# A change to a kernel

A Trainium2 kernel in Tile for eight cores. Each change is traced through the code before it is run; then its result is given, and at the end why.

## The inputs

From the reference program:

~~~python
kernel_name = 'mk_decoder_preln_d1_seqx_r4_b06325'
~~~

The reference program's inputs, by name, type and shape, before any split over the cores:

~~~text
x: bfloat16 [2, 512, 1024]
ctx_4096: bfloat16 [2, 1024, 1024]
L0_attn_Wq: bfloat16 [1024, 1024]
L0_attn_Wk: bfloat16 [1024, 1024]
L0_attn_Wv: bfloat16 [1024, 1024]
L0_attn_Wo: bfloat16 [1024, 1024]
L0_xattn_x1_scale: bfloat16 [1]
L0_xattn_x1_zp: bfloat16 [1]
L0_xattn_x2_scale: bfloat16 [1]
L0_xattn_x2_zp: bfloat16 [1]
L0_ffn_gate_w: bfloat16 [2752, 1024]
L0_ffn_up_w: bfloat16 [2752, 1024]
L0_ffn_down_w: bfloat16 [1024, 2752]
L0_ffn_gate_a: bfloat16 [16, 1024]
L0_ffn_gate_b: bfloat16 [2752, 16]
L0_ffn_up_a: bfloat16 [16, 1024]
L0_ffn_up_b: bfloat16 [2752, 16]
L0_ffn_down_a: bfloat16 [16, 2752]
L0_ffn_down_b: bfloat16 [1024, 16]
~~~

## The kernel

This version passes the check below.

~~~python
import math
import numpy as np
import concourse.bass as bass
import concourse.tile as tile
from concourse import mybir
from concourse.libnrt import ArmIdentity, get_dma_mask_from_physical
F32 = mybir.dt.float32
BF = mybir.dt.bfloat16
U8 = mybir.dt.uint8
ALU = mybir.AluOpType
ACTF = mybir.ActivationFunctionType
AX = mybir.AxisListType
GROUPS = [list(range(8))]
EPS = 1e-5
SHIFT = 34.0
LIMIT = 71.0
LOW = 16.0
SCALE = 1.0 / math.sqrt(32.0)
HT = [(128 * t, 128) for t in range(9)] + [(1152, 96), (1248, 128)]
ORDER = [*range(9), 10, 9]
def input_shard_spec():
    hg = ("core_b", "hbm")
    return {
        "x": ("core_a", None, None),
        "ctx_4096": ("core_a", None, None),
        "L0_attn_Wq": (hg, None),
        "L0_attn_Wk": (hg, None),
        "L0_attn_Wv": (hg, None),
        "L0_ffn_gate_w": ("hbm", None),
        "L0_ffn_up_w": ("hbm", None),
        "L0_ffn_down_w": (None, "hbm"),
        "L0_ffn_gate_b": ("hbm", None),
        "L0_ffn_up_b": ("hbm", None),
        "L0_ffn_down_a": (None, "hbm"),
    }
ARMS = 128
PHYSICAL = {ArmIdentity(k, n=ARMS).logical: k for k in range(ARMS)}
def _route(arm, rank):
    k = PHYSICAL[arm.logical - arm.logical % 8 + rank]
    return ArmIdentity(k, n=ARMS).pa, get_dma_mask_from_physical(int(arm), k)
def _tables():
    inv = 1.0 / 10000.0 ** (np.arange(0, 32, 2, dtype=np.float64) / 32)
    fr = np.arange(512, dtype=np.float64)[:, None] * inv[None, :]
    emb = np.concatenate([fr, fr], axis=-1)
    cos = np.tile(np.cos(emb).T, (4, 1)).astype(np.float32)
    sin = np.tile(np.sin(emb).T, (4, 1)).astype(np.float32)
    rotT = np.zeros((128, 128), np.float32)
    for h in range(4):
        for j in range(16):
            rotT[32 * h + 16 + j, 32 * h + j] = -1.0
            rotT[32 * h + j, 32 * h + 16 + j] = 1.0
    return (
        np.concatenate([cos, sin], axis=1).astype(mybir.dt.np(BF)),
        np.concatenate([rotT, np.eye(128, dtype=np.float32)], axis=1).astype(mybir.dt.np(BF)),
    )
def kernel(tc, ins, outs):
    nc = tc.nc
    out = outs[0]
    x, ctx = ins["x"], ins["ctx_4096"]
    cs_np, ri_np = _tables()
    cs_tab = nc.inline_tensor(cs_np, name="cs_tab")
    ri_tab = nc.inline_tensor(ri_np, name="ri_tab")
    ENG = mybir.EngineType
    with (
        tc.sbuf_pool(name="keep", bufs=1) as keep,
        tc.psum_pool(name="ps", bufs=2) as ps,
        tc.manual_schedule(engines={ENG.PE, ENG.Activation, ENG.SP, ENG.DVE}),
    ):
        pid_pe = nc.tensor.partition_id()
        woT = keep.tile([128, 8, 1024], BF, name="woT")
        cq = keep.tile([128, 8, 1024], BF, name="cq")
        gT = keep.tile([128, 8, 1376], BF, name="gT")
        uT = keep.tile([128, 8, 1376], BF, name="uT")
        dT = keep.tile([128, 11, 1024], BF, name="dT")
        aT = keep.tile([128, 8, 128], BF, name="aT")
        daT = keep.tile([128, 11, 128], BF, name="daT")
        bT = keep.tile([128, 1376], BF, name="bT")
        dbT = keep.tile([128, 1024], BF, name="dbT")
        ri = keep.tile([128, 256], BF, name="ri")
        rotT, ident = ri[:, 0:128], ri[:, 128:256]
        ones = keep.tile([128, 32], BF, name="ones")
        blk = keep.tile([128, 128], BF, name="blk")
        epst = keep.tile([128, 1], F32, name="epst")
        shift = keep.tile([128, 1], F32, name="shift")
        xown = keep.tile([128, 1024], BF, name="xown")
        qsc = keep.tile([128, 4], F32, name="qsc")
        qscb = keep.tile([128, 4], BF, name="qscb")
        att = tc.sbuf_pool(name="att", bufs=1)
        with (
            att as ap,
        ):
            tabs = ap.tile([128, 1024], BF, name="tabs")
            xr = ap.tile([128, 4, 1024], BF, name="xr")
            xnT = ap.tile([128, 8, 512], BF, name="xnT")
            wT = {n: ap.tile([128, 8, 256], BF, name="w" + n) for n in "qkv"}
            nc.scalar.preload_act_table_set("natural_log_exp_and_others")
            wz = keep.tile([128, 512], BF, name="wz")
            nc.vector.memset(wz[:], 0.0)
            pid_v = nc.vector.partition_id()
            def warm(n, w=[]):
                if n and not w:
                    w.append(ps.tile([128, 512], F32, name="av", bufs=1))
                for i in range(n):
                    nc.tensor.matmul(w[0][:], lhsT=wz[:, 0:128], rhs=wz[:], start=True, stop=True)
            warm(11)
            for t in range(4):
                nc.sync.dma_start(out=xr[:, t, :], in_=x[0, 128 * t : 128 * t + 128, :])
            nc.gpsimd.dma_start(out=ri[:], in_=ri_tab[:, :])
            for n, lo in (("q", 0), ("k", 0), ("t", 0), ("v", None), ("q", 128), ("k", 128)):
                if n == "t":
                    nc.sync.dma_start(out=tabs[:], in_=cs_tab[:, :])
                    continue
                w = ins["L0_attn_W" + n]
                if lo is None:
                    nc.sync.dma_start_transpose(out=wT[n][:], in_=w[:, :])
                else:
                    nc.sync.dma_start_transpose(
                        out=wT[n][:, :, lo : lo + 128], in_=w[lo : lo + 128, :]
                    )
            nc.vector.memset(ones[:], 1.0)
            nc.vector.memset(blk[:], 0.0)
            for r in range(4):
                nc.vector.memset(blk[32 * r : 32 * r + 32, 32 * r : 32 * r + 32], 1.0)
            nc.vector.memset(epst[:], EPS)
            nc.vector.memset(shift[:], -SHIFT)
            for i, n in enumerate(("x1_scale", "x1_zp", "x2_scale", "x2_zp")):
                nc.gpsimd.dma_start(
                    out=qscb[:, i : i + 1],
                    in_=ins["L0_xattn_" + n][None, :].broadcast_to([128, 1]),
                )
            gbn = keep.tile([128, 11, 128], BF, name="gbn")
            dbn = keep.tile([128, 8, 128], BF, name="dbn")
            send = keep.tile([128, 8, 2, 128], BF, name="send")
            nc.gpsimd.memset(send[:].bitcast(F32), 0.0)
            nc.gpsimd.memset(gbn[:].bitcast(F32), 0.0)
            nc.gpsimd.memset(dbn[:].bitcast(F32), 0.0)
            nc.gpsimd.memset(aT[:].bitcast(F32), 0.0)
            nc.gpsimd.memset(daT[:].bitcast(F32), 0.0)
            for t in range(4):
                nc.sync.dma_start(
                    out=cq[:, 2 * t : 2 * t + 2, :],
                    in_=ctx[0, 256 * t : 256 * t + 256, :].rearrange("(c p) f -> p c f", p=128),
                )
            pid_sp = nc.sync.partition_id()
            nc.sync.dma_start(out=xown[:], in_=x[0, bass.ds((pid_sp % 4) * 128, 128), :])
            nc.sync.dma_start_transpose(out=woT[:], in_=ins["L0_attn_Wo"][:, :])
            gw, uw, dw = (ins[f"L0_ffn_{n}_w"] for n in ("gate", "up", "down"))
            WCH = ((0, 384), (384, 768), (768, 1152), (1152, 1376))
            def load_gu(lo, hi):
                nc.sync.dma_start_transpose(out=gT[:, :, lo:hi], in_=gw[lo:hi, :])
                nc.sync.dma_start_transpose(out=uT[:, :, lo:hi], in_=uw[lo:hi, :])
            load_gu(*WCH[0])
            for off, n in ((0, "gate"), (32, "up")):
                b = ins[f"L0_ffn_{n}_b"]
                nc.gpsimd.dma_start(
                    out=gbn[:, 0:9, off : off + 16],
                    in_=b[0:1152, :].rearrange("(t p) r -> p t r", p=128),
                )
                nc.gpsimd.dma_start(out=gbn[0:96, 9, off : off + 16], in_=b[1152:1248, :])
                nc.gpsimd.dma_start(out=gbn[:, 10, off : off + 16], in_=b[1248:1376, :])
            nc.gpsimd.dma_start(
                out=dbn[:, :, 0:16], in_=ins["L0_ffn_down_b"].rearrange("(t p) r -> p t r", p=128)
            )
            cos, sin = tabs[:, 0:512], tabs[:, 512:1024]
            st = ap.tile([128, 4, 2, 6], F32, name="st")
            mv = ap.tile([128, 4, 2], F32, name="mv")
            rs = ap.tile([128, 4], F32, name="rs")
            qk = {}
            v = ap.tile([128, 4, 256], BF, name="v")
            junk = ap.tile([128, 1024], BF, name="junk")
            sm = ap.tile([128, 2], F32, name="sm")
            def stats1_act(t, i):
                nc.scalar.activation(
                    junk[:], xr[:, t, :], (ACTF.Identity, ACTF.Square)[i], accum_out=sm[:, i : i + 1]
                )
            def stats1_fin(t):
                nc.vector.tensor_scalar(mv[:, t, 0:1], sm[:, 0:1], 1.0 / 1024, None, op0=ALU.mult)
                nc.vector.tensor_tensor(sm[:, 0:1], mv[:, t, 0:1], mv[:, t, 0:1], op=ALU.mult)
                nc.vector.scalar_tensor_tensor(
                    mv[:, t, 1:2], sm[:, 1:2], 1.0 / 1024, sm[:, 0:1], op0=ALU.mult, op1=ALU.subtract
                )
                nc.vector.tensor_scalar(mv[:, t, 1:2], mv[:, t, 1:2], 0.0, None, op0=ALU.max)
            def rstd1(t):
                nc.scalar.activation(rs[:, t : t + 1], mv[:, t, 1:2], ACTF.Ln, bias=epst[:])
                nc.scalar.activation(rs[:, t : t + 1], rs[:, t : t + 1], ACTF.Exp, scale=-0.5)
            def stats1(t):
                for c in range(2):
                    nc.vector.bn_stats(st[:, t, c, :], xr[:, t, 512 * c : 512 * c + 512])
                nc.vector.bn_aggr(mv[:, t, :], st[:, t, :, :])
            xns = {}
            def normed(t):
                xns[t] = ap.tile([128, 1024], BF, name="xn", bufs=4)
                nc.vector.tensor_scalar(
                    xns[t][:], xr[:, t, :], mv[:, t, 0:1], rs[:, t : t + 1], op0=ALU.subtract, op1=ALU.mult
                )
            def flip(t, engines):
                tp = ps.tile([128, 8, 128], BF, name="tp", tag="a")
                for k in range(8):
                    nc.tensor.transpose(tp[:, k, :], xns[t][:, 128 * k : 128 * k + 128], ident)
                sl = slice(128 * t, 128 * t + 128)
                n = 8 // len(engines)
                for i, e in enumerate(engines):
                    kk = slice(n * i, n * i + n)
                    (nc.vector.tensor_copy if e == "v" else nc.scalar.copy)(xnT[:, kk, sl], tp[:, kk, :])
            qk0 = {n: ps.tile([128, 512], F32, name="qk0", tag="s") for n in "qk"}
            def proj0(t):
                for n in "qk":
                    for k in range(8):
                        nc.tensor.matmul(
                            qk0[n][:, 128 * t : 128 * t + 128], lhsT=wT[n][:, k, 0:128],
                            rhs=xnT[:, k, 128 * t : 128 * t + 128], start=(k == 0), stop=(k == 7),
                        )
            def rope(n, g, r, t1):
                t2 = ap.tile([128, 512], BF, name="t2", bufs=2)
                nc.vector.tensor_tensor(t2[:], r, sin, op=ALU.mult)
                o = ap.tile([128, 512], BF, name=f"o{n}{g}")
                nc.vector.tensor_tensor(o[:], t1[:], t2[:], op=ALU.add)
                qk[n, g] = o
            pq = {}
            def lazy(n, part):
                if n not in pq:
                    pq[n] = ps.tile([128, 512], F32, name="pqk", tag="a")
                p = pq[n]
                if part == "rot":
                    raw = ap.tile([128, 512], BF, name="raw", bufs=2)
                    nc.vector.tensor_copy(raw[:], p[:])
                    t1 = ap.tile([128, 512], BF, name="t1", bufs=2)
                    nc.vector.tensor_tensor(t1[:], p[:], cos, op=ALU.mult)
                    nc.tensor.matmul(p[:], lhsT=rotT, rhs=raw[:], start=True, stop=True)
                    rope(n, 1, p[:], t1)
                    return
                for k in range(*part):
                    nc.tensor.matmul(
                        p[:], lhsT=wT[n][:, k, 128:256], rhs=xnT[:, k, :], start=(k == 0), stop=(k == 7)
                    )
            def vproj(t, e=None):
                p = ps.tile([128, 256], F32, name="pv", tag="a")
                for k in range(8):
                    nc.tensor.matmul(
                        p[:], lhsT=xnT[:, k, 128 * t : 128 * t + 128], rhs=wT["v"][:, k, :],
                        start=(k == 0), stop=(k == 7),
                    )
                (nc.scalar.copy if e else nc.vector.tensor_copy)(v[:, t, :], p[:])
            stats1(0)
            stats1_act(1, 0)
            rstd1(0)
            stats1_act(1, 1)
            stats1(2)
            normed(0)
            rstd1(2)
            stats1(3)
            stats1_fin(1)
            rstd1(1)
            flip(0, "s")
            warm(8)
            normed(2)
            normed(1)
            rstd1(3)
            flip(2, "s")
            warm(2)
            normed(3)
            flip(1, "v")
            proj0(0)
            proj0(2)
            flip(3, "sv")
            proj0(1)
            proj0(3)
            r0 = {n: ps.tile([128, 512], F32, name="rot0", tag=t, bufs=1) for n, t in (("q", "av"), ("k", "den"))}
            raw0 = {}
            for n in "qk":
                raw0[n] = ap.tile([128, 512], BF, name="raw", bufs=2)
                nc.scalar.copy(raw0[n][:], qk0[n][:])
            t1 = {}
            for n in "qk":
                t1[n] = ap.tile([128, 512], BF, name="t1", bufs=2)
                nc.vector.tensor_tensor(t1[n][:], qk0[n][:], cos, op=ALU.mult)
                nc.tensor.matmul(r0[n][:], lhsT=rotT, rhs=raw0[n][:], start=True, stop=True)
            rope("q", 0, r0["q"][:], t1["q"])
            rope("k", 0, r0["k"][:], t1["k"])
            vproj(0, nc.scalar)
            vproj(1, nc.scalar)
            nc.vector.tensor_copy(qsc[:], qscb[:])
            inv = keep.tile([128, 2], F32, name="inv")
            nc.vector.reciprocal(inv[:, 0:1], qsc[:, 0:1])
            nc.vector.reciprocal(inv[:, 1:2], qsc[:, 2:3])
            nz = keep.tile([128, 2], F32, name="nz")
            nc.vector.tensor_scalar(nz[:, 0:1], qsc[:, 1:2], -1.0, None, op0=ALU.mult)
            nc.vector.tensor_scalar(nz[:, 1:2], qsc[:, 3:4], -1.0, None, op0=ALU.mult)
            ss = keep.tile([128, 1], F32, name="ss")
            nc.vector.tensor_tensor(ss[:], qsc[:, 0:1], qsc[:, 2:3], op=ALU.mult)
            es, acc = {}, {}
            def score(g, kc, half):
                if half == 0:
                    es[g, kc] = ap.tile([128, 4, 512], BF, name="es", bufs=3)
                s = ps.tile([128, 2, 512], F32, name="s", tag="s")
                for j in range(2):
                    h = 2 * half + j
                    nc.tensor.matmul(
                        s[:, j, :],
                        lhsT=qk["k", g][32 * h : 32 * h + 32, 128 * kc : 128 * kc + 128],
                        rhs=qk["q", g][32 * h : 32 * h + 32, :],
                        start=True, stop=True,
                    )
                nc.scalar.activation(
                    es[g, kc][:, 2 * half : 2 * half + 2, :], s[:], ACTF.Exp, scale=SCALE
                )
            def weigh(g, kc):
                if kc == 0:
                    acc[g] = (
                        ps.tile([128, 512], F32, name="av", bufs=1),
                        ps.tile([128, 512], F32, name="den", bufs=1),
                    )
                av, den = acc[g]
                for h in range(4):
                    nc.tensor.matmul(
                        av[32 * h : 32 * h + 32, :],
                        lhsT=v[:, kc, 128 * g + 32 * h : 128 * g + 32 * h + 32],
                        rhs=es[g, kc][:, h, :], start=(kc == 0), stop=(kc == 3),
                    )
                for h in range(4):
                    nc.tensor.matmul(
                        den[32 * h : 32 * h + 32, :], lhsT=ones[:, 0:32],
                        rhs=es[g, kc][:, h, :], start=(kc == 0), stop=(kc == 3),
                    )
                if kc == 3:
                    if g == 0:
                        rden, num = (ap.tile([128, 512], F32, name=n) for n in ("rden", "num"))
                        nc.vector.tensor_copy(rden[:], den[:])
                        nc.vector.tensor_copy(num[:], av[:])
                        acc[g] = num, rden
            def normalise(g):
                num, den = acc[g]
                if g == 0:
                    rden = den
                    nc.vector.reciprocal(rden[:], den[:])
                else:
                    rden = ap.tile([128, 512], F32, name="rden1")
                    nc.scalar.activation(rden[:], den[:], ACTF.Ln, scale=math.exp(-SHIFT))
                    nc.scalar.activation(rden[:], rden[:], ACTF.Exp, bias=shift[:], scale=-1.0)
                nc.vector.tensor_tensor(
                    send[:, bass.ds((pid_v // 4) * 4, 4), g, :],
                    num[:].rearrange("p (s t) -> p s t", s=4),
                    rden[:].rearrange("p (s t) -> p s t", s=4), op=ALU.mult,
                )
            def filler(n):
                w = ps.tile([128, 512], F32, name="fil", tag="a")
                for i in range(n):
                    nc.tensor.matmul(w[:], lhsT=wz[:, 0:128], rhs=wz[:], start=True, stop=True)
            steps = [(g, kc) for g in range(2) for kc in range(4)]
            n2 = ap.tile([128, 2, 2], F32, name="n2")
            sqs = {}
            def square(n, g):
                sqs[n, g] = ap.tile([128, 512], BF, name="sq", bufs=4)
                nc.vector.tensor_tensor(sqs[n, g][:], qk[n, g][:], qk[n, g][:], op=ALU.mult)
            def norms(n, g):
                p = ps.tile([128, 512], F32, name="nrm", tag="a")
                nc.tensor.matmul(p[:], lhsT=blk[:], rhs=sqs[n, g][:], start=True, stop=True)
                nc.vector.tensor_reduce(n2[:, "qk".index(n), g : g + 1], p[:], axis=AX.X, op=ALU.max)
            kb = ap.tile([128, 2], F32, name="kb")
            kb2 = ap.tile([128, 2], BF, name="kb2")
            def mean_k(g):
                nc.vector.tensor_reduce(kb[:, g : g + 1], qk["k", g][:], axis=AX.X, op=ALU.add)
                nc.vector.scalar_tensor_tensor(
                    kb2[:, g : g + 1], kb[:, g : g + 1], (LIMIT / LOW / 512) ** 2, kb[:, g : g + 1],
                    op0=ALU.mult, op1=ALU.mult,
                )
            unsafe = ap.tile([1, 1], mybir.dt.int32, name="unsafe")
            def verdict():
                p = ps.tile([128, 2], F32, name="pkb", tag="a")
                nc.tensor.matmul(p[:], lhsT=blk[:], rhs=kb2[:], start=True, stop=True)
                b2 = ap.tile([128, 4], F32, name="b2")
                nc.vector.tensor_tensor(b2[:, 0:2], n2[:, 0, :], n2[:, 1, :], op=ALU.mult)
                nc.vector.tensor_tensor(b2[:, 2:4], n2[:, 0, :], p[:], op=ALU.mult)
                ok = ap.tile([128, 4], BF, name="ok")
                nc.vector.tensor_scalar(ok[:], b2[:], (LIMIT / SCALE) ** 2, None, op0=ALU.is_le)
                p = ps.tile([32, 4], F32, name="cnt", tag="a")
                nc.tensor.matmul(p[:], lhsT=ones[:], rhs=ok[:], start=True, stop=True)
                c = ap.tile([1, 1], F32, name="cnt")
                nc.vector.tensor_reduce(c[:], p[0:1, :], axis=AX.X, op=ALU.add)
                nc.vector.tensor_scalar(unsafe[:], c[:], 512.0, None, op0=ALU.is_lt)
            fill = {
                0: [
                    lambda: mean_k(0), lambda: square("q", 0), lambda: square("k", 0),
                    lambda: vproj(2), lambda: lazy("q", (0, 4)),
                ],
                1: [lambda: lazy("q", (4, 8)), lambda: lazy("k", (0, 4))],
                2: [lambda: lazy("q", "rot"), lambda: lazy("k", (4, 8)), lambda: vproj(3)],
                3: [lambda: lazy("k", "rot"), lambda: square("q", 1), lambda: square("k", 1), lambda: norms("q", 0)],
                4: [lambda: norms("k", 0), lambda: norms("q", 1), lambda: mean_k(1)],
                5: [lambda: norms("k", 1), lambda: filler(1)],
                6: [lambda: verdict(), lambda: normalise(0), lambda: filler(1)],
            }
            for i, st_ in enumerate(steps):
                score(*st_, 0)
                score(*st_, 1)
                if i >= 1:
                    weigh(*steps[i - 1])
                for f in fill.get(i, ()):
                    f()
            ENGS = (ENG.PE, ENG.Activation, ENG.DVE)
            bad = nc.values_load(unsafe[0:1, 0:1], engines=ENGS, min_val=0, max_val=1)
            weigh(1, 3)
            normalise(1)
            for case in tc.Switch({e: bad for e in ENGS}, 2):
                if case == 0:
                    continue
                for g in range(2):
                    for h in range(4):
                        hs = slice(32 * h, 32 * h + 32)
                        for qt in range(4):
                            s = ps.tile([128, 512], F32, name="fs", tag="s")
                            nc.tensor.matmul(
                                s[:], lhsT=qk["q", g][hs, 128 * qt : 128 * qt + 128], rhs=qk["k", g][hs, :],
                                start=True, stop=True,
                            )
                            m = ap.tile([128, 2], F32, name="fm", bufs=2)
                            nc.vector.tensor_reduce(m[:, 0:1], s[:], axis=AX.X, op=ALU.max)
                            nc.vector.tensor_scalar(m[:, 0:1], m[:, 0:1], -SCALE, None, op0=ALU.mult)
                            e = ap.tile([128, 512], BF, name="fe", bufs=2)
                            nc.scalar.activation(
                                e[:], s[:], ACTF.Exp, bias=m[:, 0:1], scale=SCALE, accum_out=m[:, 1:2]
                            )
                            nc.vector.reciprocal(m[:, 1:2], m[:, 1:2])
                            nc.vector.tensor_scalar(e[:], e[:], m[:, 1:2], None, op0=ALU.mult)
                            p = ps.tile([128, 4, 128], BF, name="fp", tag="a")
                            for kc in range(4):
                                nc.tensor.transpose(p[:, kc, :], e[:, 128 * kc : 128 * kc + 128], ident)
                            eT = ap.tile([128, 4, 128], BF, name="feT", bufs=2)
                            nc.vector.tensor_copy(eT[:], p[:])
                            o = ps.tile([128, 128], F32, name="fo", tag="av", bufs=1)
                            for kc in range(4):
                                nc.tensor.matmul(
                                    o[hs, :], lhsT=v[:, kc, 128 * g + 32 * h : 128 * g + 32 * h + 32],
                                    rhs=eT[:, kc, :], start=(kc == 0), stop=(kc == 3),
                                )
                            nc.vector.tensor_copy(send[hs, bass.ds((pid_v // 4) * 4 + qt, 1), g, :], o[hs, :][:, None, :])
            for t in range(8):
                u = ap.tile([128, 1024], U8, name="cu", bufs=2)
                nc.gpsimd.tensor_scalar(u[:], cq[:, t, :], inv[:, 1:2], qsc[:, 3:4], op0=ALU.mult, op1=ALU.add)
                nc.gpsimd.tensor_scalar(cq[:, t, :], u[:], 1.0, nz[:, 1:2], op0=ALU.mult, op1=ALU.add)
        with (
            tc.sbuf_pool(name="mid", bufs=1) as mp,
        ):
            recv = keep.tile([128, 8, 256], BF, name="recv")
            with tc.collective(replica_groups=GROUPS, shared_outs=[recv[:]], sems=1) as cc:
                (sem,) = cc.sems
                n = cc.remote_dma_broadcast_einops(
                    recv[:], send[:].rearrange("p s g t -> p s (g t)"), remote_sem=sem,
                    rearrange="R p S f -> S p R f",
                )
                cc.wait_inc(sem, n, acquire=[recv[:]])
            wm = ps.tile([128, 512], F32, name="den", bufs=1)
            def warm2(n):
                for i in range(n):
                    nc.tensor.matmul(wm[:], lhsT=wz[:, 0:128], rhs=wz[:], start=True, stop=True)
            warm2(4)
            at = recv[:].rearrange("p r f -> p (r f)")
            nc.sync.dma_start_transpose(out=aT[:, :, 0:16], in_=ins["L0_ffn_gate_a"][:, :])
            nc.sync.dma_start_transpose(out=aT[:, :, 32:48], in_=ins["L0_ffn_up_a"][:, :])
            for ch in WCH[1:]:
                load_gu(*ch)
            tls = {n: mp.tile([128, 2, 128], BF, name="tl" + n) for n in "om"}
            for n in "om":
                nc.vector.memset(tls[n][:].bitcast(F32), 0.0)
            x1 = mp.tile([128, 1024], F32, name="x1")
            x2 = mp.tile([128, 1024], F32, name="x2")
            st2 = mp.tile([128, 2, 3, 6], F32, name="st2")
            mv2 = mp.tile([128, 2, 2], F32, name="mv2")
            rs2 = mp.tile([128, 2], F32, name="rs2")
            nm2 = mp.tile([128, 2], F32, name="nm2")
            def stat(i, c, src):
                nc.vector.bn_stats(st2[:, i, c, :], src)
            def norm(i, src):
                nc.vector.bn_aggr(mv2[:, i, :], st2[:, i, :, :])
                nc.scalar.activation(rs2[:, i : i + 1], mv2[:, i, 1:2], ACTF.Ln, bias=epst[:])
                nc.scalar.activation(rs2[:, i : i + 1], rs2[:, i : i + 1], ACTF.Exp, scale=-0.5)
                nc.vector.tensor_scalar(nm2[:, i : i + 1], mv2[:, i, 0:1], -1.0, None, op0=ALU.mult)
            CH = ((0, 512, "a"), (512, 256, "a"), (768, 256, "av"))
            xp = []
            for j, (lo, n, tag) in enumerate(CH):
                sl = slice(lo, lo + n)
                o = ps.tile([128, n], F32, name="pm", tag=tag, bufs=2 if tag == "a" else 1)
                xp.append(o)
                nc.tensor.matmul(o[:], lhsT=ident, rhs=xown[:, sl], start=True, stop=False)
                for k in range(8):
                    nc.tensor.matmul(
                        o[:], lhsT=at[:, bass.ds((pid_pe // 4) * 1024 + 128 * k, 128)], rhs=woT[:, k, sl],
                        start=False, stop=(k == 7),
                    )
                stat(0, j, o[:])
            norm(0, x1)
            warm2(14)
            q1 = mp.tile([128, 1024], BF, name="q1")
            rsi = mp.tile([128, 1], F32, name="rsi")
            nc.vector.tensor_tensor(rsi[:], rs2[:, 0:1], inv[:, 0:1], op=ALU.mult)
            bi = mp.tile([128, 1], F32, name="bi")
            nc.vector.scalar_tensor_tensor(
                bi[:], nm2[:, 0:1], rsi[:], qsc[:, 1:2], op0=ALU.mult, op1=ALU.add
            )
            f = mp.tile([128, 1024], U8, name="f")
            nc.vector.tensor_scalar(f[:, 0:512], xp[0][:], rsi[:], bi[:], op0=ALU.mult, op1=ALU.add)
            nc.scalar.activation(f[:, 512:768], xp[1][:], ACTF.Identity, bias=bi[:], scale=rsi[:])
            nc.scalar.activation(f[:, 768:1024], xp[2][:], ACTF.Identity, bias=bi[:], scale=rsi[:])
            nc.vector.tensor_scalar(q1[:, 0:512], f[:, 0:512], 1.0, nz[:, 0:1], op0=ALU.mult, op1=ALU.add)
            nc.vector.tensor_scalar(q1[:, 512:1024], f[:, 512:1024], 1.0, nz[:, 0:1], op0=ALU.mult, op1=ALU.add)
            def transposed(src, dst):
                for c in range(2):
                    p = ps.tile([128, 4, 128], BF, name="ptr", tag="s")
                    for k in range(4):
                        kk = 4 * c + k
                        nc.tensor.transpose(p[:, k, :], src[:, 128 * kk : 128 * kk + 128], ident)
                    if c == 0:
                        nc.vector.tensor_copy(dst[:, 0:4, :], p[:])
                    else:
                        nc.scalar.copy(dst[:, 4:8, :], p[:])
            q1T = mp.tile([128, 8, 128], BF, name="q1T")
            for (lo, n, _), p in zip(CH, xp):
                nc.scalar.copy(x1[:, lo : lo + n], p[:])
            transposed(q1, q1T)
            for j, (lo, n, tag) in enumerate(CH):
                sl = slice(lo, lo + n)
                o = ps.tile([128, n], F32, name="pm", tag=tag, bufs=2 if tag == "a" else 1)
                for k in range(8):
                    nc.tensor.matmul(o[:], lhsT=q1T[:, k, :], rhs=cq[:, k, sl], start=(k == 0), stop=(k == 7))
                nc.vector.scalar_tensor_tensor(x2[:, sl], o[:], ss[:], x1[:, sl], op0=ALU.mult, op1=ALU.add)
                stat(1, j, x2[:, sl])
            norm(1, x2)
            warm2(10)
            h = mp.tile([128, 1024], BF, name="h")
            nc.vector.tensor_tensor(bi[:], nm2[:, 1:2], rs2[:, 1:2], op=ALU.mult)
            nc.vector.tensor_scalar(
                h[:, 0:512], x2[:, 0:512], mv2[:, 1, 0:1], rs2[:, 1:2], op0=ALU.subtract, op1=ALU.mult
            )
            nc.scalar.activation(h[:, 512:1024], x2[:, 512:1024], ACTF.Identity, bias=bi[:], scale=rs2[:, 1:2])
            hT = mp.tile([128, 8, 128], BF, name="hT")
            transposed(h, hT)
            for t0, tag in ((0, "av"), (8, "den")):
                p = ps.tile([128, 8, 128], BF, name="pb", tag=tag, bufs=1)
                for t in range(t0, min(t0 + 8, 11)):
                    lo, n = HT[t]
                    nc.tensor.transpose(p[:, t - t0, 0:n], gbn[0:n, t, :], ident[0:n, 0:n])
                if t0 == 0:
                    nc.vector.tensor_copy(bT[:, 0:1024], p[:].rearrange("p t f -> p (t f)"))
                else:
                    nc.vector.tensor_copy(bT[:, 1024:1152], p[:, 0, :])
                    nc.vector.tensor_copy(bT[:, 1152:1248], p[:, 1, 0:96])
                    nc.vector.tensor_copy(bT[:, 1248:1376], p[:, 2, :])
            tc.keep_in_program_order(nc.scalar.preload_act_table(ACTF.Silu))
            hall = mp.tile([128, 8, 1024], BF, name="hall")
            with tc.collective(replica_groups=GROUPS, shared_outs=[hall[:]], sems=1) as cc:
                (sem,) = cc.sems
                n = cc.remote_dma_broadcast_einops(
                    hall[:], hT[:].rearrange("p k t -> p (k t)"), remote_sem=sem, repeat="R p f -> S p R f",
                )
                cc.wait_inc(sem, n, acquire=[hall[:]])
            nc.sync.dma_start_transpose(out=daT[:, 0:10, 0:16], in_=ins["L0_ffn_down_a"][:, 0:1280])
            nc.sync.dma_start_transpose(out=daT[:, 10:11, 0:16], in_=ins["L0_ffn_down_a"][:, 1248:1376])
            nc.sync.dma_start_transpose(out=dT[:, 0:10, :], in_=dw[:, 0:1280])
            nc.sync.dma_start_transpose(out=dT[:, 10:11, :], in_=dw[:, 1248:1376])
            pall = [mp.tile([128, 512], BF, name=f"pall{c}") for c in range(2)]
            yall = [mp.tile([128, 8, 256], BF, name=f"yall{c}") for c in range(4)]
            for y in yall:
                nc.gpsimd.memset(y[:].bitcast(F32), 0.0)
            def gate_up(hx, name, between=lambda: None):
                hid = mp.tile([128, 11, 128], BF, name="hid" + name)
                tp = ps.tile([128, 128], F32, name="tlp", tag="a")
                for k in range(8):
                    nc.tensor.matmul(tp[:], lhsT=aT[:, k, :], rhs=hx[:, k, :], start=(k == 0), stop=(k == 7))
                tl = tls[name]
                nc.vector.tensor_copy(tl[0:16, 0, :], tp[0:16, :])
                nc.vector.tensor_copy(tl[32:48, 1, :], tp[32:48, :])
                for t0 in range(0, 11, 4):
                    tiles = [HT[t] for t in ORDER[t0 : t0 + 4]]
                    gu = ps.tile([128, 2, 4, 128], F32, name="gu", tag="s")
                    gp, up = gu[:, 0], gu[:, 1]
                    for i, (lo, m) in enumerate(tiles):
                        for w, p, r0 in ((gT, gp, 0), (uT, up, 1)):
                            for k in range(8):
                                nc.tensor.matmul(
                                    p[0:m, i, :], lhsT=w[:, k, lo : lo + m], rhs=hx[:, k, :],
                                    start=(k == 0), stop=False,
                                )
                            nc.tensor.matmul(
                                p[0:m, i, :], lhsT=bT[:, lo : lo + m], rhs=tl[:, r0, :],
                                start=False, stop=True,
                            )
                    sg = mp.tile([128, 4, 128], F32, name="sg", bufs=2)
                    full = [(0, len(tiles), 128)] if t0 < 8 else [(0, 2, 128), (2, 3, 96)]
                    for a, b, m in full:
                        nc.scalar.activation(sg[0:m, a:b, :], gp[0:m, a:b, :], ACTF.Silu)
                        nc.vector.tensor_tensor(
                            hid[0:m, t0 + a : t0 + b, :], up[0:m, a:b, :], sg[0:m, a:b, :], op=ALU.mult
                        )
                    if t0 == 4:
                        between()
                return hid
            mate = (pid_v // 2) * 2 + (1 - (pid_v % 2))
            hT2 = mp.tile([128, 8, 128], BF, name="hT2")
            def pick_mate():
                nc.vector.tensor_copy(
                    hT2[:].rearrange("p k t -> p (k t)"),
                    hall[:].rearrange("p r f -> p (r f)")[:, bass.ds(mate * 1024, 1024)],
                )
            hid_o = gate_up(hT, "o", pick_mate)
            p = ps.tile([128, 8, 128], BF, name="pdb", tag="a")
            for t in range(8):
                nc.tensor.transpose(p[:, t, :], dbn[:, t, :], ident)
            nc.vector.tensor_copy(dbT[:], p[:].rearrange("p t f -> p (t f)"))
            hid_m = gate_up(hT2, "m")
            def down_lora(hid, name):
                tp = ps.tile([128, 128], F32, name="dlp", tag="a")
                for i, t in enumerate(ORDER):
                    m = HT[t][1]
                    nc.tensor.matmul(tp[:], lhsT=daT[0:m, t, :], rhs=hid[0:m, i, :], start=(i == 0), stop=(i == 10))
                dl = mp.tile([128, 128], BF, name="dl" + name)
                nc.vector.tensor_copy(dl[:], tp[:])
                return dl
            dn = [0]
            def down(hid, dl, width, done):
                for c in range(1024 // width):
                    sl = slice(width * c, width * c + width)
                    p = ps.tile([128, width], F32, name="pd", tag=("av", "den")[dn[0] % 2], bufs=1)
                    dn[0] += 1
                    for i, t in enumerate(ORDER):
                        m = HT[t][1]
                        nc.tensor.matmul(
                            p[:], lhsT=hid[0:m, i, :], rhs=dT[0:m, t, sl], start=(i == 0), stop=False,
                        )
                    nc.tensor.matmul(p[:], lhsT=dl[:], rhs=dbT[:, sl], start=False, stop=True)
                    done(c, sl, p)
            dl_o = down_lora(hid_o, "o")
            dl_m = down_lora(hid_m, "m")
            with tc.collective(
                replica_groups=GROUPS, shared_outs=[t[:] for t in pall + yall], sems=6
            ) as cc:
                def send_to(arm, rank, dst, src, sem):
                    pa, mask = _route(arm, rank)
                    cc.remote_dma(
                        dst, src, remote_sem=sem, pid=pa.pnc, routing_id=pa.rid, dma_engine_mask=mask
                    )
                    return mask.bit_count()
                def arrivals(arm, me, senders):
                    me = PHYSICAL[arm.logical - arm.logical % 8 + me]
                    return sum(
                        get_dma_mask_from_physical(PHYSICAL[arm.logical - arm.logical % 8 + r], me).bit_count()
                        for r in senders
                    )
                def mate_done(c, sl, p):
                    part = mp.tile([128, 512], BF, name=f"part{c}")
                    nc.scalar.copy(part[:], p[:])
                    for arm in tc.SwitchCoreId([ENG.Pool], n=ARMS):
                        r = arm.logical % 8
                        send_to(arm, r ^ 1, pall[c][:], part[:], cc.sems[c])
                        cc.wait_inc(cc.sems[c], arrivals(arm, r, [r ^ 1]), acquire=[pall[c][:]])
                down(hid_m, dl_m, 512, mate_done)
                def own_done(c, sl, p):
                    if c % 2 == 0:
                        m = slice(256 * c, 256 * c + 512)
                        nc.vector.tensor_tensor(
                            x2[:, m], x2[:, m], pall[c // 2][:], op=ALU.add,
                        )
                    nc.vector.tensor_tensor(yall[c][:, 0, :], p[:], x2[:, sl], op=ALU.add)
                    for arm in tc.SwitchCoreId([ENG.Pool], n=ARMS):
                        r = arm.logical % 8
                        if r:
                            send_to(arm, 0, yall[c][:, r, :], yall[c][:, 0, :], cc.sems[2 + c])
                        else:
                            cc.wait_inc(
                                cc.sems[2 + c], arrivals(arm, 0, range(1, 8)), acquire=[yall[c][:, 1:8, :]]
                            )
                    nc.sync.dma_start(
                        out=out.rearrange("b (s p) f -> p (b s) f", p=128)[:, :, sl], in_=yall[c][:]
                    )
                down(hid_o, dl_o, 256, own_done)
~~~

## The check

Each version is built for the chip and then run in the instruction-level simulator with its race detector on. The run must end, and the outputs must be finite and agree with the reference within bounds. A version can fail by a data race, a semaphore race, a deadlock, NaN or inf, wrong values, a read of memory that it has not written, or a refusal by the build. The simulator fills memory that was never written with NaN and refuses most reads of bytes that still belong to an earlier tile. Tile gives a tile its slot at its first write; tiles of one tag take their slots in the order in which the code first writes them, while other ready work may be reordered; a deadlock over slots is found when the kernel is built.

## Change 1, to the kernel above

~~~diff
--- before.py
+++ after.py
@@ -283,6 +283,8 @@
             inv = keep.tile([128, 2], F32, name="inv")
             nc.vector.reciprocal(inv[:, 0:1], qsc[:, 0:1])
             nc.vector.reciprocal(inv[:, 1:2], qsc[:, 2:3])
+            lninv = keep.tile([128, 1], F32, name="lninv")
+            nc.scalar.activation(lninv[:], inv[:, 0:1], ACTF.Ln)
             nz = keep.tile([128, 2], F32, name="nz")
             nc.vector.tensor_scalar(nz[:, 0:1], qsc[:, 1:2], -1.0, None, op0=ALU.mult)
             nc.vector.tensor_scalar(nz[:, 1:2], qsc[:, 3:4], -1.0, None, op0=ALU.mult)
@@ -311,37 +313,47 @@
                         ps.tile([128, 512], F32, name="den", bufs=1),
                     )
                 av, den = acc[g]
-                for h in range(4):
-                    nc.tensor.matmul(
-                        av[32 * h : 32 * h + 32, :],
-                        lhsT=v[:, kc, 128 * g + 32 * h : 128 * g + 32 * h + 32],
-                        rhs=es[g, kc][:, h, :], start=(kc == 0), stop=(kc == 3),
-                    )
-                for h in range(4):
-                    nc.tensor.matmul(
-                        den[32 * h : 32 * h + 32, :], lhsT=ones[:, 0:32],
-                        rhs=es[g, kc][:, h, :], start=(kc == 0), stop=(kc == 3),
-                    )
+                def values():
+                    for h in range(4):
+                        nc.tensor.matmul(
+                            av[32 * h : 32 * h + 32, :],
+                            lhsT=v[:, kc, 128 * g + 32 * h : 128 * g + 32 * h + 32],
+                            rhs=es[g, kc][:, h, :], start=(kc == 0), stop=(kc == 3),
+                        )
+                def sums():
+                    for h in range(4):
+                        nc.tensor.matmul(
+                            den[32 * h : 32 * h + 32, :], lhsT=ones[:, 0:32],
+                            rhs=es[g, kc][:, h, :], start=(kc == 0), stop=(kc == 3),
+                        )
+                for part in (sums, values) if (g, kc) == (1, 3) else (values, sums):
+                    part()
                 if kc == 3:
                     if g == 0:
                         rden, num = (ap.tile([128, 512], F32, name=n) for n in ("rden", "num"))
                         nc.vector.tensor_copy(rden[:], den[:])
                         nc.vector.tensor_copy(num[:], av[:])
                         acc[g] = num, rden
-            def normalise(g):
-                num, den = acc[g]
-                if g == 0:
-                    rden = den
-                    nc.vector.reciprocal(rden[:], den[:])
-                else:
-                    rden = ap.tile([128, 512], F32, name="rden1")
-                    nc.scalar.activation(rden[:], den[:], ACTF.Ln, scale=math.exp(-SHIFT))
-                    nc.scalar.activation(rden[:], rden[:], ACTF.Exp, bias=shift[:], scale=-1.0)
+            def ship(g, num, rden, s0, n):
+                sl = slice(128 * s0, 128 * (s0 + n))
                 nc.vector.tensor_tensor(
-                    send[:, bass.ds((pid_v // 4) * 4, 4), g, :],
-                    num[:].rearrange("p (s t) -> p s t", s=4),
-                    rden[:].rearrange("p (s t) -> p s t", s=4), op=ALU.mult,
-                )
+                    send[:, bass.ds((pid_v // 4) * 4 + s0, n), g, :],
+                    num[:, sl].rearrange("p (s t) -> p s t", s=n),
+                    rden[:, sl].rearrange("p (s t) -> p s t", s=n), op=ALU.mult,
+                )
+            def invert0():
+                nc.vector.reciprocal(acc[0][1][:], acc[0][1][:])
+            def finish():
+                num, den = acc[1]
+                rden = ap.tile([128, 512], F32, name="rden1")
+                weigh(1, 3)
+                nc.scalar.activation(rden[:], den[:], ACTF.Ln, scale=math.exp(-SHIFT))
+                for c in range(2):
+                    sl = slice(256 * c, 256 * c + 256)
+                    nc.scalar.activation(rden[:, sl], rden[:, sl], ACTF.Exp, bias=shift[:], scale=-1.0)
+                ship(0, *acc[0], 0, 4)
+                for c in range(2):
+                    ship(1, num, rden, 2 * c, 2)
             def filler(n):
                 w = ps.tile([128, 512], F32, name="fil", tag="a")
                 for i in range(n):
@@ -388,7 +400,7 @@
                 3: [lambda: lazy("k", "rot"), lambda: square("q", 1), lambda: square("k", 1), lambda: norms("q", 0)],
                 4: [lambda: norms("k", 0), lambda: norms("q", 1), lambda: mean_k(1)],
                 5: [lambda: norms("k", 1), lambda: filler(1)],
-                6: [lambda: verdict(), lambda: normalise(0), lambda: filler(1)],
+                6: [lambda: verdict(), invert0, lambda: filler(1)],
             }
             for i, st_ in enumerate(steps):
                 score(*st_, 0)
@@ -399,10 +411,9 @@
                     f()
             ENGS = (ENG.PE, ENG.Activation, ENG.DVE)
             bad = nc.values_load(unsafe[0:1, 0:1], engines=ENGS, min_val=0, max_val=1)
-            weigh(1, 3)
-            normalise(1)
             for case in tc.Switch({e: bad for e in ENGS}, 2):
                 if case == 0:
+                    finish()
                     continue
                 for g in range(2):
                     for h in range(4):
@@ -454,6 +465,16 @@
                 for i in range(n):
                     nc.tensor.matmul(wm[:], lhsT=wz[:, 0:128], rhs=wz[:], start=True, stop=True)
             warm2(4)
+            pb = ps.tile([128, 16, 128], BF, name="pb", tag="s")
+            pdb = ps.tile([128, 8, 128], BF, name="pdb", tag="s")
+            for t, (lo, n) in enumerate(HT):
+                nc.tensor.transpose(pb[:, t, 0:n], gbn[0:n, t, :], ident[0:n, 0:n])
+            for t in range(8):
+                nc.tensor.transpose(pdb[:, t, :], dbn[:, t, :], ident)
+            nc.scalar.copy(bT[:, 0:1152], pb[:, 0:9, :].rearrange("p t f -> p (t f)"))
+            nc.scalar.copy(bT[:, 1152:1248], pb[:, 9, 0:96])
+            nc.scalar.copy(bT[:, 1248:1376], pb[:, 10, :])
+            nc.scalar.copy(dbT[:], pdb[:].rearrange("p t f -> p (t f)"))
             at = recv[:].rearrange("p r f -> p (r f)")
             nc.sync.dma_start_transpose(out=aT[:, :, 0:16], in_=ins["L0_ffn_gate_a"][:, :])
             nc.sync.dma_start_transpose(out=aT[:, :, 32:48], in_=ins["L0_ffn_up_a"][:, :])
@@ -470,39 +491,42 @@
             nm2 = mp.tile([128, 2], F32, name="nm2")
             def stat(i, c, src):
                 nc.vector.bn_stats(st2[:, i, c, :], src)
-            def norm(i, src):
+            bi = mp.tile([128, 2], F32, name="bi")
+            def norm(i, scale, bias):
                 nc.vector.bn_aggr(mv2[:, i, :], st2[:, i, :, :])
                 nc.scalar.activation(rs2[:, i : i + 1], mv2[:, i, 1:2], ACTF.Ln, bias=epst[:])
-                nc.scalar.activation(rs2[:, i : i + 1], rs2[:, i : i + 1], ACTF.Exp, scale=-0.5)
                 nc.vector.tensor_scalar(nm2[:, i : i + 1], mv2[:, i, 0:1], -1.0, None, op0=ALU.mult)
-            CH = ((0, 512, "a"), (512, 256, "a"), (768, 256, "av"))
+                nc.scalar.activation(rs2[:, i : i + 1], rs2[:, i : i + 1], ACTF.Exp, scale=-0.5, bias=scale)
+                nc.scalar.activation(
+                    bi[:, i : i + 1], nm2[:, i : i + 1], ACTF.Identity, scale=rs2[:, i : i + 1], bias=bias
+                )
+            CH = ((0, 384, "a"), (384, 384, "a"), (768, 256, "av"))
             xp = []
             for j, (lo, n, tag) in enumerate(CH):
                 sl = slice(lo, lo + n)
                 o = ps.tile([128, n], F32, name="pm", tag=tag, bufs=2 if tag == "a" else 1)
                 xp.append(o)
                 nc.tensor.matmul(o[:], lhsT=ident, rhs=xown[:, sl], start=True, stop=False)
+            for j, (lo, n, tag) in enumerate(CH):
+                sl, o = slice(lo, lo + n), xp[j]
                 for k in range(8):
                     nc.tensor.matmul(
                         o[:], lhsT=at[:, bass.ds((pid_pe // 4) * 1024 + 128 * k, 128)], rhs=woT[:, k, sl],
                         start=False, stop=(k == 7),
                     )
                 stat(0, j, o[:])
-            norm(0, x1)
-            warm2(14)
+            norm(0, lninv[:], qsc[:, 1:2])
+            warm2(12)
             q1 = mp.tile([128, 1024], BF, name="q1")
-            rsi = mp.tile([128, 1], F32, name="rsi")
-            nc.vector.tensor_tensor(rsi[:], rs2[:, 0:1], inv[:, 0:1], op=ALU.mult)
-            bi = mp.tile([128, 1], F32, name="bi")
-            nc.vector.scalar_tensor_tensor(
-                bi[:], nm2[:, 0:1], rsi[:], qsc[:, 1:2], op0=ALU.mult, op1=ALU.add
-            )
             f = mp.tile([128, 1024], U8, name="f")
-            nc.vector.tensor_scalar(f[:, 0:512], xp[0][:], rsi[:], bi[:], op0=ALU.mult, op1=ALU.add)
-            nc.scalar.activation(f[:, 512:768], xp[1][:], ACTF.Identity, bias=bi[:], scale=rsi[:])
-            nc.scalar.activation(f[:, 768:1024], xp[2][:], ACTF.Identity, bias=bi[:], scale=rsi[:])
-            nc.vector.tensor_scalar(q1[:, 0:512], f[:, 0:512], 1.0, nz[:, 0:1], op0=ALU.mult, op1=ALU.add)
-            nc.vector.tensor_scalar(q1[:, 512:1024], f[:, 512:1024], 1.0, nz[:, 0:1], op0=ALU.mult, op1=ALU.add)
+            cols = [slice(lo, lo + n) for lo, n, _ in CH]
+            rsi, zero = rs2[:, 0:1], nz[:, 0:1]
+            nc.vector.tensor_scalar(f[:, cols[0]], xp[0][:], rsi, bi[:, 0:1], op0=ALU.mult, op1=ALU.add)
+            for c in (1, 2):
+                nc.scalar.activation(f[:, cols[c]], xp[c][:], ACTF.Identity, bias=bi[:, 0:1], scale=rsi)
+            nc.scalar.activation(q1[:, cols[1]], f[:, cols[1]], ACTF.Identity, bias=zero)
+            for c in (0, 2):
+                nc.vector.tensor_scalar(q1[:, cols[c]], f[:, cols[c]], 1.0, zero, op0=ALU.mult, op1=ALU.add)
             def transposed(src, dst):
                 for c in range(2):
                     p = ps.tile([128, 4, 128], BF, name="ptr", tag="s")
@@ -524,27 +548,16 @@
                     nc.tensor.matmul(o[:], lhsT=q1T[:, k, :], rhs=cq[:, k, sl], start=(k == 0), stop=(k == 7))
                 nc.vector.scalar_tensor_tensor(x2[:, sl], o[:], ss[:], x1[:, sl], op0=ALU.mult, op1=ALU.add)
                 stat(1, j, x2[:, sl])
-            norm(1, x2)
-            warm2(10)
+            norm(1, 0.0, 0.0)
+            warm2(9)
             h = mp.tile([128, 1024], BF, name="h")
-            nc.vector.tensor_tensor(bi[:], nm2[:, 1:2], rs2[:, 1:2], op=ALU.mult)
-            nc.vector.tensor_scalar(
-                h[:, 0:512], x2[:, 0:512], mv2[:, 1, 0:1], rs2[:, 1:2], op0=ALU.subtract, op1=ALU.mult
-            )
-            nc.scalar.activation(h[:, 512:1024], x2[:, 512:1024], ACTF.Identity, bias=bi[:], scale=rs2[:, 1:2])
+            for lo, hi in ((0, 512), (512, 640)):
+                nc.vector.tensor_scalar(
+                    h[:, lo:hi], x2[:, lo:hi], mv2[:, 1, 0:1], rs2[:, 1:2], op0=ALU.subtract, op1=ALU.mult
+                )
+            nc.scalar.activation(h[:, 640:1024], x2[:, 640:1024], ACTF.Identity, bias=bi[:, 1:2], scale=rs2[:, 1:2])
             hT = mp.tile([128, 8, 128], BF, name="hT")
             transposed(h, hT)
-            for t0, tag in ((0, "av"), (8, "den")):
-                p = ps.tile([128, 8, 128], BF, name="pb", tag=tag, bufs=1)
-                for t in range(t0, min(t0 + 8, 11)):
-                    lo, n = HT[t]
-                    nc.tensor.transpose(p[:, t - t0, 0:n], gbn[0:n, t, :], ident[0:n, 0:n])
-                if t0 == 0:
-                    nc.vector.tensor_copy(bT[:, 0:1024], p[:].rearrange("p t f -> p (t f)"))
-                else:
-                    nc.vector.tensor_copy(bT[:, 1024:1152], p[:, 0, :])
-                    nc.vector.tensor_copy(bT[:, 1152:1248], p[:, 1, 0:96])
-                    nc.vector.tensor_copy(bT[:, 1248:1376], p[:, 2, :])
             tc.keep_in_program_order(nc.scalar.preload_act_table(ACTF.Silu))
             hall = mp.tile([128, 8, 1024], BF, name="hall")
             with tc.collective(replica_groups=GROUPS, shared_outs=[hall[:]], sems=1) as cc:
@@ -602,10 +615,6 @@
                     hall[:].rearrange("p r f -> p (r f)")[:, bass.ds(mate * 1024, 1024)],
                 )
             hid_o = gate_up(hT, "o", pick_mate)
-            p = ps.tile([128, 8, 128], BF, name="pdb", tag="a")
-            for t in range(8):
-                nc.tensor.transpose(p[:, t, :], dbn[:, t, :], ident)
-            nc.vector.tensor_copy(dbT[:], p[:].rearrange("p t f -> p (t f)"))
             hid_m = gate_up(hT2, "m")
             def down_lora(hid, name):
                 tp = ps.tile([128, 128], F32, name="dlp", tag="a")
@@ -616,18 +625,17 @@
                 nc.vector.tensor_copy(dl[:], tp[:])
                 return dl
             dn = [0]
-            def down(hid, dl, width, done):
-                for c in range(1024 // width):
-                    sl = slice(width * c, width * c + width)
-                    p = ps.tile([128, width], F32, name="pd", tag=("av", "den")[dn[0] % 2], bufs=1)
-                    dn[0] += 1
-                    for i, t in enumerate(ORDER):
-                        m = HT[t][1]
-                        nc.tensor.matmul(
-                            p[:], lhsT=hid[0:m, i, :], rhs=dT[0:m, t, sl], start=(i == 0), stop=False,
-                        )
-                    nc.tensor.matmul(p[:], lhsT=dl[:], rhs=dbT[:, sl], start=False, stop=True)
-                    done(c, sl, p)
+            def down(hid, dl, width, c, done):
+                sl = slice(width * c, width * c + width)
+                p = ps.tile([128, width], F32, name="pd", tag=("av", "den")[dn[0] % 2], bufs=1)
+                dn[0] += 1
+                for i, t in enumerate(ORDER):
+                    m = HT[t][1]
+                    nc.tensor.matmul(
+                        p[:], lhsT=hid[0:m, i, :], rhs=dT[0:m, t, sl], start=(i == 0), stop=False,
+                    )
+                nc.tensor.matmul(p[:], lhsT=dl[:], rhs=dbT[:, sl], start=False, stop=True)
+                done(c, sl, p)
             dl_o = down_lora(hid_o, "o")
             dl_m = down_lora(hid_m, "m")
             with tc.collective(
@@ -652,7 +660,6 @@
                         r = arm.logical % 8
                         send_to(arm, r ^ 1, pall[c][:], part[:], cc.sems[c])
                         cc.wait_inc(cc.sems[c], arrivals(arm, r, [r ^ 1]), acquire=[pall[c][:]])
-                down(hid_m, dl_m, 512, mate_done)
                 def own_done(c, sl, p):
                     if c % 2 == 0:
                         m = slice(256 * c, 256 * c + 512)
@@ -671,4 +678,7 @@
                     nc.sync.dma_start(
                         out=out.rearrange("b (s p) f -> p (b s) f", p=128)[:, :, sl], in_=yall[c][:]
                     )
-                down(hid_o, dl_o, 256, own_done)
+                for c in range(2):
+                    down(hid_m, dl_m, 512, c, mate_done)
+                    down(hid_o, dl_o, 256, 2 * c, own_done)
+                    down(hid_o, dl_o, 256, 2 * c + 1, own_done)
~~~

### Trace

1. The diff in order.
- `lninv` [128,1] F32 in `keep`: ACT `Ln` of `inv[:, 0:1]`.
- `weigh`: matmuls split into `values` and `sums`, sums first for (1,3). `normalise` becomes `ship`, `invert0`, `finish`; `finish` runs in case 0 of the Switch.
- `pb` [128,16,128] BF and `pdb` [128,8,128] BF on tag "s", with ACT copies to `bT` and `dbT`; the old blocks on "av", "den" and "a" go.
- `norm` takes scale and bias; `bi` becomes [128,2]; `rsi` is now `rs2[:, 0:1]`.
- `CH` becomes 384, 384, 256; the identity matmuls are hoisted.
- `f`, `q1` and `h` are divided anew between DVE and ACT.
- `down` makes one chunk per call, in order m0, o0, o1, m1, o2, o3.

2. `lninv`. DVE writes `inv[:, 0:1]` two lines earlier from `qsc`, itself copied from the DMA'd `qscb`. `Ln` sits in the preloaded `natural_log_exp` set. The value is -ln(scale). In `norm(0, lninv[:], qsc[:, 1:2])`, exp(-0.5·ln(var+eps) - ln(scale)) = rstd/scale, the old `rsi`, provided the scale is positive. Then `bi` = -mean·rstd/scale + zp, the old expression. For `norm(1, 0.0, 0.0)`, `rs2` is rstd and `bi[:, 1:2]` is -mean·rstd. Does anything still want plain rstd in column 0? `x1` is copied from `xp`, and only `f` reads `rsi`; nothing does.

3. Same-engine reads on ACT: `Exp` writes `rs2` and the next `Identity` takes it as `scale`. The Trainium skill (VectorE page) warns that a scalar operand written by the immediately preceding instruction can be read stale without a semaphore. Here both are declared tile accesses, so Tile records the read-after-write and emits the wait; no critical section encloses them. Closed.

4. Late binding in `weigh` and `finish`. `values` and `sums` are called at once, so `kc`, `g`, `av`, `den` are current. `acc[0]` is replaced by `(num, rden)` at weigh(0,3), run at i=4; `invert0` at i=6 inverts `acc[0][1]` = `rden`. `ship(0, *acc[0], 0, 4)` passes num, rden: slice 0:512, s=4. For g=1: c=0 gives columns 0:256, slots base+0..1; c=1 gives 256:512, slots base+2..3. All four slots of both groups are written. `num` for g=1 is PSUM and `rden1` is SBUF, so DVE has one PSUM input.

5. `Ln` on `den` after `sums`: while PE writes `av` in (1,3), ACT reads `den`. Separate one-bank tiles, so no collision. ACT writes `rden1` columns 256:512 while DVE may read 0:256; the bytes are disjoint and each half has its own dependency.

6. The Switch. weigh(1,0), (1,1), (1,2) run at i=5, 6, 7 before `values_load`; kc=3 runs in case 0 on PE, ACT, DVE, exactly the switched engines. Does case 1 still fill `send`? It loops over g=0,1, h=0..3, qt=0..3, writing every quadrant and slot itself, so dropping the earlier ship of g=0 leaves no hole. Its `fo` takes tag "av" (bufs=1), still held by `acc[1][0]` until case 0's ship. In code order that last reader lies before the first `fo` write, so tag order holds if the release is accounted inside case 0. The printed lines do not show how a release inside one arm is accounted in another; no cycle follows from what is printed. `fo` begins with `start=True`, so an unfinished sum there does not leak into it. After the Switch, `wm` on "den" begins with `start=True` too.

7. `pb` bytes: 16·128·2 = 4096, equal to `score`'s [2,512] F32 slot on "s"; `pdb` is 2048. Two slots of two banks, two of "a", one "av", one "den": 8 banks still. Each transpose output is 256 bytes, or 192 for t=9 at offset 2304, all in one bank. The ACT copy reads `pb[:, 0:9, :]`, 2304 bytes over two banks; the skill's advanced page allows one instruction to read several banks. Entries 0..8 are all written 128 wide; 9 is read at 0:96, as written; 10 fully. `bT` gets 0:1152, 1152:1248, 1248:1376, matching `HT`. Sources `gbn` and `dbn` are memset then DMA'd in the earlier section, before these reads. `bT` and `dbT` lie in `keep`, and readers `gate_up` and `down` come later.

8. Slots on "s": `pb`, `pdb`, then two `ptr`. The ACT copies that free them take their data only from PE transposes, which take theirs only from Pool memsets and DMAs. ACT has nothing ahead of them that needs `ptr`. No cycle.

9. `CH`: `xp[0]` and `xp[1]` take both "a" slots (1536 bytes each), `xp[2]` takes "av". Three accumulation groups are open together, but in separate banks, so a `start` in one cannot clear another's bits. Their `start=False` matmuls follow in PE order. `bn_stats` gets 384, 384, 256, below the 512 used earlier; counts were already unequal at 512, 256, 256. The second round's `pm` needs `xp` freed: the last readers are the `x1` copies, issued before `transposed(q1, q1T)`.

10. Column coverage. `f`: 0:384 DVE, 384:768 and 768:1024 ACT. `q1`: columns 1 on ACT, 0 and 2 on DVE, bias `nz` [128,1] F32. `h`: 0:512, 512:640, then 640:1024 on ACT. No gap.

11. `down` order. Slots: m0 av, o0 den, o1 av, m1 den, o2 av, o3 den. o0 adds `pall[0]` to `x2[:, 0:512]`; o2 has c=2, so `pall[1]` and 512:1024. Both `pall` writes precede their reads. Could the Pool waits cross cores in a ring? Every core sends part0 before waiting on sem 0. Core 0 then waits on sems 2 and 3 for yall0 and yall1 from cores 1..7, which need only part0 exchanges. Only then does core 0 send part1; core 1 waits for it having already sent yall0 and yall1. Core 0's later waits on sems 4 and 5 follow its part1. No ring. Each of the six semaphores still carries one exchange. m1's PSUM slot waits for DVE's o0 add, which waits only for part0.

12. Space: `keep` gains four bytes before padding and `mid` loses `rsi`; negligible.

13. Weighing: no certain fault appears. The riskiest new access is case 0's finishing of `av` and `den`, opened outside the Switch, with `fo` reusing "av" in the other arm; the code order of `finish()` before the `fo` loop, and `start=(kc == 0)`, close it as far as printed. The residual risk is a build-time slot deadlock there. The forecast is a pass.

Verdict before the run: it passes the check (chance of passing: 75 in 100).

### Result

The version deadlocked.

~~~text
concourse.bass_interp.DeadlockException: Deadlock detected!
Tile fo_681 (needed by I-682, InstMatmult from kernel.py::443) is waiting for a slot of tag 'av' of pool 'ps' (bufs=1); all of that tag's slots are held by av_573.
If the tiles on a line above must be live at the same time, raise bufs= for their tag or give some of them another tag.
Core 0, ins I-683, InstMatmult from kernel.py::443 deadlocked waiting for instruction I-682, InstMatmult from kernel.py::443 to start in instruction I-683
Core 0, ins I-684, InstMatmult from kernel.py::443 deadlocked waiting for instruction I-683, InstMatmult from kernel.py::443 to start in instruction I-684
Core 0, ins I-686, InstTensorCopy from kernel.py::447 deadlocked waiting for instruction I-685, InstMatmult from kernel.py::443 to complete in instruction I-686
Core 0, ins I-688, InstMatmult from kernel.py::423 deadlocked waiting for instruction I-685, InstMatmult from kernel.py::443 to start in instruction I-688
Core 0, ins I-690, InstTensorReduce from kernel.py::428 deadlocked waiting for instruction I-688, InstMatmult from kernel.py::423 to complete in instruction I-690
Core 0, ins I-690, InstTensorReduce from kernel.py::428 deadlocked waiting for instruction I-686, InstTensorCopy from kernel.py::447 to start in instruction I-690
Core 0, ins I-691, InstTensorScalarPtr from kernel.py::429 deadlocked waiting for instruction I-690, InstTensorReduce from kernel.py::428 to complete in instruction I-691
Core 0, ins I-693, InstActivation from kernel.py::431 deadlocked waiting for instruction I-691, InstTensorScalarPtr from kernel.py::429 to complete in instruction I-693
Core 0, ins I-693, InstActivation from kernel.py::431 deadlocked waiting for instruction I-690, InstTen
~~~

## Trying a fix

The message says that `fo_681`, first written by the matmul I-682, waits for the single slot of tag 'av', held by `av_573`. The holder is `acc[1][0]`: `weigh(1, 0)` opens it before the Switch, and change 1 moves its last uses, `weigh(1, 3)` and `ship`, into `finish()` in case 0. Case 1 never runs that arm, yet its `fo` asks for the same slot, and the tile opened outside is likely given back only after the join. The other printed Core 0 lines follow from I-682; the last is cut. Before the change both uses preceded the Switch. The repair must give `fo` a slot that is free on entering case 1. Tag "a" has two, whose last outer users end before the Switch, and `finish()` can stay in case 0. No tile of case 1 asks for "den", the other tag left open.

~~~diff
--- before.py
+++ after.py
@@ -439,5 +439,5 @@
                             eT = ap.tile([128, 4, 128], BF, name="feT", bufs=2)
                             nc.vector.tensor_copy(eT[:], p[:])
-                            o = ps.tile([128, 128], F32, name="fo", tag="av", bufs=1)
+                            o = ps.tile([128, 128], F32, name="fo", tag="a")
                             for kc in range(4):
                                 nc.tensor.matmul(
~~~

In case 1 `fp` and `fo` now alternate over the two slots of "a"; `fp` is freed by the copy to `eT` and `fo` by the copy to `send`, so neither waits for the other arm. A [128, 128] F32 tile fits the slot, and PSUM stays at eight banks. The risk left is the release of `av` and `den` after the join, which `pm` and `wm` need, or a fault later in the change that the deadlock hid. A pass is likelier. Chance of passing: 80 in 100.

The patched version passed the check.

The run confirms that the build gets past the slot wait and that `wm` and `pm` get "den" and "av" after the join; the patched version was not run on a chip. It does not show that case 1 was executed. The patch cures the fault and keeps `finish()` in case 0. It gives up the separate slot of `fo`, which now shares the two slots of "a" with `fp` in the fallback arm.

## Why change 1 failed

The tile language makes a release depend on all accessors of the tile. With the message this gives the rule: a slot opened before a Switch and last used in one arm is not free for another arm, which never runs those accesses. Before the change, `weigh(1, 3)` and `normalise(1)` stood ahead of `for case in tc.Switch`, so the last reader of `av` came before either arm.

On a chip. The build stops while the instructions are being ordered, so no program exists and nothing reaches a chip.

The trace in hindsight. Step 6 went wrong. It found the exact pair, `fo` on "av" against `acc[1][0]`, then closed it with "tag order holds if the release is accounted inside case 0" and "no cycle follows from what is printed". Code order between two arms was taken as execution order, although `finish()` stands under `if case == 0` and is followed by `continue`. Step 13 repeats this: it names a slot deadlock there as the residual risk, yet lets the code order and `start=(kc == 0)` close it, though `start` governs the accumulated values and frees no slot.

Step 11 is false in its mechanism: it treats the `cc.wait_inc` calls as Pool waits that hold back core 0's send of the second part. By default such a call executes nothing; accesses to the `acquire=` buffers wait for its count, and core 0's send of the second part is not one of them. The conclusion, no ring, survives.

To carry over. When a change moves the last use of a tile opened before a Switch into one arm, look for a tile of the same tag first written in another arm. That arm cannot count on the release, and needs a slot that the tiles still open do not hold.
